# A change to a kernel

A Trainium2 kernel in raw Bass. Each change is traced through the code before it is run; then its result is given, and at the end why.

## The inputs

The reference program's inputs, by name, type and shape:

~~~text
x: float32 [6250, 128]
src: int32 [106250]
dst: int32 [106250]
edge_attr_16: float32 [106250, 16]
edge_attr_3: float32 [106250, 3]
edge_weight: float32 [106250]
edge_weight1: float32 [106250, 1]
L0_gnn_Wq: float32 [128, 128]
L0_gnn_bq: float32 [128]
L0_gnn_Wk: float32 [128, 128]
L0_gnn_bk: float32 [128]
L0_gnn_Wv: float32 [128, 128]
L0_gnn_bv: float32 [128]
L0_gnn_We1: float32 [128, 1]
L0_gnn_be1: float32 [128]
L0_gnn_We2: float32 [8, 128]
L0_gnn_be2: float32 [8]
L0_gnn_Wo: float32 [128, 128]
L0_gnn_bo: float32 [128]
L0_gnn_ln_g: float32 [128]
L0_gnn_ln_b: float32 [128]
L1_gnn_W_l: float32 [128, 128]
L1_gnn_b_l: float32 [128]
L1_gnn_W_r: float32 [128, 128]
L1_gnn_b_r: float32 [128]
L1_gnn_att: float32 [4, 32]
L1_gnn_bias: float32 [128]
L2_gnn_W: float32 [128, 128]
L2_gnn_att_src: float32 [128]
L2_gnn_att_dst: float32 [128]
L2_gnn_bias: float32 [128]
L2_gnn_gamma: float32 [128]
L2_gnn_beta: float32 [128]
L3_gnn_Wr0: float32 [128, 128]
L3_gnn_br0: float32 [128]
L3_gnn_Ws0: float32 [128, 128]
L3_gnn_Wr1: float32 [128, 128]
L3_gnn_br1: float32 [128]
L3_gnn_Ws1: float32 [128, 128]
~~~

## The kernel

This version passes the check below. Parts that the changes do not touch are left out, as marked.

~~~python
from contextlib import ExitStack, contextmanager
import concourse.bass as bass
from concourse import mybir
P = 128
N = 6250
E = 106250
D = 128
NB = 50
NP = NB * P
G = 7
R = 126
W = G * P
T = R * G
# ... lines 14 to 16 left out
CG = 9
NCH = R // CG
CT = CG * G
RING = 19
LAG = 15
# ... lines 22 to 35 left out
class Stage:
# ... lines 37 to 42 left out
    def sb(self, name, shape, dt=F32):
        return self.stack.enter_context(self.nc.sbuf_tensor(f"{self.name}_{name}", shape, dt))
    def ps(self, name, shape, dt=F32):
        return self.stack.enter_context(self.nc.psum_tensor(f"{self.name}_ps_{name}", shape, dt))
# ... lines 47 to 49 left out
        st = Stage(nc, name, stack)
# ... lines 51 to 79 left out
class Order:
    def __init__(self, nc, name, keep, edges, by_tile):
# ... lines 82 to 85 left out
        sb = lambda n, s, dt=F32: edges.enter_context(nc.sbuf_tensor(f"{name}_{n}", s, dt))
        self.base = keep.enter_context(nc.sbuf_tensor(f"{name}_base", [1, R * 8], I32))
        self.rel = keep.enter_context(nc.sbuf_tensor(f"{name}_rel", [P, T], F32))
# ... lines 89 to 103 left out
    sb = lambda n, s, dt=F32: keep.enter_context(nc.sbuf_tensor(f"const_{n}", s, dt))
    c.ident, c.ident_bf = sb("ident", [P, P]), sb("ident_bf", [P, P], BF16)
    c.lane, c.column = sb("lane", [P, 1]), sb("column", [P, P])
    c.before, c.after = sb("before", [P, P]), sb("after", [P, P])
# ... lines 108 to 113 left out
        heads = st.sb("heads", [2, 2, P])
# ... lines 115 to 162 left out
def sort_edges(nc, c, o, key_d, other_d, weight_d, real_d, counts, count_next, weights, spare, turns, x, tables, fold):
    with stage(nc, f"load_{o.name}") as st:
# ... lines 165 to 179 left out
        cleared, hot_ready, hot_used, counted, copied, summed = (
# ... lines 181 to 274 left out
        ps_x, ps_y = ps_sums[:, 0:P], ps_sums[:, P:P + 3 * D]
# ... lines 276 to 446 left out
def sort_and_sum(nc, c, o, key_d, other_d, weight_d, real_d, counts, o0, alpha, spill, acc):
    heads = H0
    with stage(nc, f"place_{o.name}") as st:
# ... lines 450 to 524 left out
        rows = st.sb("rows", [P, 3, G, D])
        msg, hot = st.sb("msg", [P, 2, G, D]), st.sb("hot", [P, 2, G, P])
        ps_sum = st.ps("sum", [P, 2, 8, P])
        rows_in = [st.sem(f"rows_in{s}") for s in range(3)]
        squared, hot_ready, msg_ready, summed, added = (
            st.sem(n) for n in ("squared", "hot_ready", "msg_ready", "summed", "added"))
        n_slots = R + 3
        with nc.Block() as block:
# ... lines 533 to 602 left out
            def _(act):
                def low_one_hot(g):
# ... lines 605 to 607 left out
                    act.activation(lo_t[:, g % 2], low_all[:, g % 2].rearrange("p (j e) -> p j e", e=P), ACT.Square,
                                   bias=c.minus_lane[:, 0:1]).then_inc(low_squared, 1)
                    act.wait_ge(low_squared, g + 1)
                    act.activation(lo_t[:, g % 2], lo_t[:, g % 2], ACT.Relu, bias=c.ones[:, 0:1],
                                   scale=-1.0).then_inc(lo_t_ready, 1)
                def one_hot(w):
                    if w >= 2:
                        act.wait_ge(summed, w - 1)
                    for j in range(G):
                        t = w * G + j
                        act.activation(hot[:, w % 2, j], c.column[:], ACT.Square, bias=o0.rel[:, t:t + 1],
                                       scale=-1.0).then_inc(squared, 1)
                    act.wait_ge(squared, G * (w + 1))
                    act.activation(hot[:, w % 2], hot[:, w % 2], ACT.Relu, bias=c.ones[:, 0:1],
                                   scale=-1.0).then_inc(hot_ready, 1)
# ... lines 623 to 628 left out
            def _(dve):
# ... lines 630 to 666 left out
                def message(w):
                    dve.wait_ge(rows_in[w % 3], 16 * (w // 3 + 1))
                    if w >= 2:
                        dve.wait_ge(summed, w - 1)
                    dve.tensor_tensor(msg[:, w % 2].rearrange("p g (h d) -> p (g h) d", h=heads),
                                      rows[:, w % 3].rearrange("p g (h d) -> p (g h) d", h=heads),
                                      over_tiles(alpha[:, w * G * heads:(w + 1) * G * heads], D // heads),
                                      ALU.mult).then_inc(msg_ready, 1)
# ... lines 675 to 706 left out
def rows_by_group(nc, c, o):
    with stage(nc, f"rows_{o.name}") as st:
        rows = st.sb("rows", [R, W, 4])
        key, rel = st.sb("key", [R, W]), st.sb("rel", [R, W])
# ... lines 711 to 770 left out
def rows_to_columns(nc, c, name, pairs, copies=()):
    with stage(nc, name) as st:
        ps = st.ps("turn", [P, 2, 8, P])
# ... lines 774 to 825 left out
def edge_scores(nc, c, o, name, table, table_w, window, window_w, spill, spill_at, scores, heads, mode, k):
    with stage(nc, name) as st:
        idx = st.sb("idx", [P, SLOTS, G], I32)
        rel = st.sb("rel", [P, SLOTS, G], BF16)
        rows = st.sb("rows", [P, SLOTS, G, table_w])
# ... lines 831 to 834 left out
        ps_rel, ps_x = st.ps("rel", [P, 8, P]), st.ps("x", [P, 8, P])
# ... lines 836 to 854 left out
        with nc.Block() as block:
            @block.scalar
            def _(act):
                def columns_and_windows(i, s):
                    gi = SLOTS * i + s
                    act.wait_ge(consumed, gi + 1)
                    act.copy(rel[:, s], group(o.rel_bf, gi)).then_inc(rel_staged, 1)
                    if bias_mode:
                        act.copy(length[:, s], group(o.weight, gi)).then_inc(len_staged, 1)
# ... lines 864 to 869 left out
                def hidden_layer(i, s):
                    gi = SLOTS * i + s
                    if bias_mode:
                        act.wait_ge(len_spread, gi + 1)
                        act.wait_ge(biased, gi + 1)
                        act.activation(hidden[:], ps_len[:, 0:G, :], ACT.Silu, bias=k["be1"],
                                       scale=k["we1"]).then_inc(hid_ready, 1)
                if bias_mode:
                    act.wait_ge(turn_ready, 1)
                    act.activation(v[:], u[:], ACT.Sin, bias=half_pi[:, 0:1], scale=-two_pi).then_inc(sined, 1)
# ... lines 880 to 898 left out
            def _(sp):
                sp.sem_inc(spill_done, SLOTS)
                with sp.Fori(0, R // SLOTS) as i:
                    for s in range(SLOTS):
                        gi = SLOTS * i + s
                        sp.wait_ge(gathered[s], (16 * G) * (i + 1))
                        sp.dma_start(spill[bass.ds(gi * P, P), :].rearrange("p (g d) -> p g d", g=G),
                                     rows[:, s, :, spill_at:spill_at + D]).then_inc(spilled[s], 16)
# ... lines 907 to 912 left out
            def _(pe):
                def spread_columns(i, s):
                    gi = SLOTS * i + s
                    pe.wait_ge(rel_staged, gi + 1)
                    pe.wait_ge(hot_ready, gi + 1)
# ... lines 918 to 928 left out
                def expand_windows(i, s):
                    gi = SLOTS * i + s
                    pe.wait_ge(hot_ready, gi + 2)
# ... lines 932 to 946 left out
            def _(dve):
                def one_hot(i, s):
                    gi = SLOTS * i + s
                    dve.wait_ge(spread, gi + 1)
                    dve.tensor_scalar(hot_t[:, s], ps_rel[:, 0:G, :], c.lane[:, 0:1], None,
                                      ALU.is_equal).then_inc(hot_ready, 1)
                def score(i, s):
# ... lines 954 to 959 left out
                    if mode == "dot":
                        dve.tensor_tensor(prod[:], ps_x[:, 0:G, :], rows[:, s, :, 0:D], ALU.mult).then_inc(consumed, 1)
# ... lines 962 to 969 left out
                    elif mode == "gat2":
                        dve.tensor_tensor(prod[:], ps_x[:, 0:G, :], rows[:, s], ALU.add).then_inc(consumed, 1)
# ... lines 972 to 978 left out
                    else:
                        dve.tensor_tensor(prod[:], rows[:, s], per_tile(k["att"]), ALU.mult).then_inc(multiplied, 1)
# ... lines 981 to 983 left out
                        dve.tensor_tensor(act_m[:, 0, 0:G], ps_x[:, 0:G, 0], red[:], ALU.add).then_inc(consumed, 1)
# ... lines 985 to 990 left out
                dve.sem_inc(hot_ready, 1)
# ... lines 992 to 1008 left out
def weighted_sum(nc, c, o, name, acc, alpha, heads, spill=None, table=None):
    with stage(nc, name) as st:
        rows = st.sb("rows", [P, SLOTS, G, D])
        hot, msg = st.sb("hot", [P, SLOTS, G, P]), st.sb("msg", [P, SLOTS, G, D])
        idx = st.sb("idx", [P, SLOTS, G], I32)
        ps_sum = st.ps("sum", [P, SLOTS, 8, P])
        per_slot = lambda n: [st.sem(f"{n}{s}") for s in range(SLOTS)]
        loaded, ready, hot_ready, summed = (per_slot(n) for n in ("loaded", "ready", "hot_ready", "summed"))
# ... lines 1017 to 1020 left out
        if spill is not None:
            ps_diff = st.ps("diff", [P, 8, P])
            rel_rows = st.sb("rel_rows", [8, SLOTS, P], BF16)
            differed, rel_loaded, squared = per_slot("differed"), per_slot("rel_loaded"), st.sem("squared")
# ... lines 1025 to 1031 left out
        with nc.Block() as block:
            if spill is not None:
# ... lines 1034 to 1044 left out
                def _(pool):
                    for s in range(SLOTS):
                        pool.sem_inc(ready[s], 1)
                    with pool.Fori(0, R // SLOTS) as i:
                        for s in range(SLOTS):
                            pool.wait_ge(summed[s], i + 1)
# ... lines 1051 to 1056 left out
                def _(act):
                    with act.Fori(0, R // SLOTS) as i:
                        for s in range(SLOTS):
                            gi = SLOTS * i + s
                            act.wait_ge(differed[s], i + 2)
                            act.wait_ge(summed[s], i + 1)
                            act.activation(hot[:, s], ps_diff[:, 0:G, :], ACT.Square).then_inc(squared, 1)
                            act.wait_ge(squared, gi + 2)
                            act.activation(hot[:, s], hot[:, s], ACT.Relu, bias=c.ones[:, 0:1],
                                           scale=-1.0).then_inc(hot_ready[s], 1)
            else:
                @block.scalar
                def _(act):
                    with act.Fori(0, R // SLOTS) as i:
                        for s in range(SLOTS):
                            act.wait_ge(ready[s], i + 1)
                            act.copy(idx[:, s], group(o.other, SLOTS * i + s)).then_inc(idx_staged[s], 1)
# ... lines 1074 to 1085 left out
            def _(dve):
                def gathered_messages(i, s):
                    dve.tensor_tensor(hot[:, s], per_tile(c.column[:]), over_tiles(group(o.rel, SLOTS * i + s), P),
                                      ALU.is_equal).then_inc(hot_ready[s], 1)
# ... lines 1090 to 1096 left out
                def add(i, s, base=None):
                    base = base or first_keys(SLOTS * i + s, 1)
                    dve.wait_ge(summed[s], i + 2)
                    for j in range(G):
# ... lines 1101 to 1105 left out
                        dve.tensor_tensor(at, at, ps_sum[:, s, j, :], ALU.add).then_inc(added[s][j], 1)
# ... lines 1107 to 1124 left out
            def _(pe):
                def differences(i, s):
                    gi = SLOTS * i + s
                    pe.wait_ge(rel_loaded[s], 16 * (i + 1))
                    pe.wait_ge(squared, gi + 1)
# ... lines 1130 to 1133 left out
                def sums(i, s):
                    pe.wait_ge(hot_ready[s], i + 1)
# ... lines 1136 to 1140 left out
                    mm.then_inc(summed[s], 1)
                for s in range(SLOTS):
                    pe.sem_inc(summed[s], 1)
# ... lines 1144 to 1147 left out
                else:
                    for s in range(SLOTS):
                        pe.sem_inc(differed[s], 1)
                    pe.sem_inc(squared, 1)
                    pipelined(pe, R // SLOTS, SLOTS, differences, sums)
def gather_conv(nc, c, o, name, acc, alpha, table, k, unit=None, deep=9, near=3):
    own, nodes, last = k["own"], k["nodes"], k.get("residual") is not None
    UB = 4
# ... lines 1156 to 1163 left out
    with stage(nc, name) as st:
        rows = st.sb("rows", [P, deep, G, D])
        hot, msg = st.sb("hot", [P, near, G, P]), st.sb("msg", [P, near, G, D])
        ps_sum, ps_n = st.ps("sum", [P, near, 8, P]), st.ps("n", [P, 2, UB, P])
# ... lines 1168 to 1177 left out
        fetched = [st.sem(f"fetched{s}") for s in range(deep)]
        hot_ready, msg_ready, summed, added = (st.sem(n) for n in ("hot_ready", "msg_ready", "summed", "added"))
# ... lines 1180 to 1186 left out
        with nc.Block() as block:
            @block.scalar
            def _(act):
                def take_turned(u):
# ... lines 1191 to 1193 left out
                    act.copy(xt[:, 0:size(u)], ps_n[:, 0, 0:size(u)]).then_inc(xt_ready, 1)
                def take_base(u):
                    act.wait_ge(produced, u + 1)
                    act.copy(of(nodes, u), ps_n[:, 1, 0:size(u)]).then_inc(base_ready, 1)
# ... lines 1198 to 1200 left out
                def normalize(u):
# ... lines 1202 to 1208 left out
                    for q in range(size(u)):
                        act.activation(z[:, u % 2, q, :], h[:, u % 2, q, :], ACT.Identity, bias=shift[:, u % 2, q:q + 1],
                                       scale=rs[:, u % 2, q:q + 1]).then_inc(normed, 1)
                flags = o.payload.rearrange("(t p) f -> p t f", p=P)
                for g in range(R + 2):
# ... lines 1214 to 1217 left out
                    if unit is not None and g < R:
                        act.wait_ge(msg_ready, g + 1)
# ... lines 1220 to 1226 left out
            def _(pool):
                for g in range(R):
                    if g >= deep:
                        pool.wait_ge(msg_ready, g - deep + 1)
                    for j in range(G):
# ... lines 1232 to 1235 left out
                        ).then_inc(fetched[g % deep], 16)
# ... lines 1237 to 1251 left out
            def _(dve):
                link = Chain(dve, steps)
                def message(g):
                    n = g % near
                    if g >= near:
                        dve.wait_ge(summed, g - near + 1)
                    dve.tensor_tensor(hot[:, n], per_tile(c.column[:]), over_tiles(group(o.rel, g), P),
                                      ALU.is_equal).then_inc(hot_ready, 1)
                    dve.wait_ge(fetched[g % deep], 16 * G * (g // deep + 1))
                    dve.tensor_tensor(msg[:, n], rows[:, g % deep], over_tiles(group(alpha, g), D),
                                      ALU.mult).then_inc(msg_ready, 1)
                def add(g):
# ... lines 1264 to 1267 left out
                    dve.wait_ge(summed, g + 1)
                    for j in range(G):
                        at = parts[j % 2][:, bass.ds(base[j], P)]
                        dve.wait_ge(added, g * G + (j + 1 if j else 2))
                        dve.tensor_tensor(at, at, ps_sum[:, n, j, :], ALU.add).then_inc(added, 1)
# ... lines 1273 to 1314 left out
            def _(pe):
                def sums(g):
                    pe.wait_ge(hot_ready, g + 1)
                    pe.wait_ge(msg_ready, g + 1)
                    if g >= near:
                        pe.wait_ge(added, (g - near + 1) * G + 2)
                    for j in range(G):
                        mm = pe.matmul(ps_sum[:, g % near, j, :], msg[:, g % near, j, :], hot[:, g % near, j, :],
                                       start=True, stop=True)
                    mm.then_inc(summed, 1)
                def turn_own(u):
                    if u:
                        pe.wait_ge(xt_ready, u)
                    for q in range(size(u)):
                        mm = pe.transpose(ps_n[:, 0, q, :], own[:, units[u][0] + q, :], c.ident[:])
# ... lines 1330 to 1359 left out
def attend(nc, c, o, name, table, table_w, window, window_w, acc, heads, att):
    A, B = (2, 2) if heads == 4 else (1, 1)
    NR = B * CT
    two_sided = att is not None
    C = table_w // heads if two_sided else D // heads
    banks = [(0, 3), (3, 6), (6, G)] if two_sided else [(0, G)]
    nb = len(banks)
    halves = ((0, 4), (4, G))
    last_step = R + LAG + 1
    with stage(nc, name) as st:
        rows = st.sb("rows", [P, RING, G, table_w])
        win = st.sb("win", [P, 3, G, window_w])
# ... lines 1372 to 1379 stand in the diff
        keep, chain_low, state = (st.sb(n, [A, 2, B, 64]) for n in ("keep", "chain_low", "state"))
        carry = st.sb("carry", [A, 2, NR])
# ... lines 1382 to 1393 stand in the diff
        rel_in = [st.sem(f"rel_in{s}") for s in range(2)]
        flags_in = [st.sem(f"flags_in{s}") for s in range(2)]
        (filled, squared_t, squared, hot_t_ready, hot_ready, expanded, mixed, scored, msg_ready, summed, added, cleared,
         steps) = (
            st.sem(n) for n in ("filled", "squared_t", "squared", "hot_t_ready", "hot_ready", "expanded", "mixed", "scored",
                                "msg_ready", "summed", "added", "cleared", "steps"))
        (turned, edges_out, edges_turned, carries_out, carries_turned, factor_spread, fade_ready, exp_in, exp_ready, weighed,
         alpha_turned, alpha_ready) = (
# ... lines 1402 to 1408 stand in the diff
            return n - 1 if left == 0 and 1 <= n <= NCH else None
        with nc.Block() as block:
            @block.gpsimd
# ... lines 1412 to 1418 stand in the diff
                            rows[:, g % RING, j, :], None, table,
                            bass.IndirectOffsetOnAxis(ap=o.other[:, t:t + 1].bitcast(U32), axis=0)
                        ).then_inc(fetched[g % RING], 16)
            @block.sync
            def _(sp):
                for g in range(-1, last_step):
# ... lines 1425 to 1429 left out
                    if 0 <= g < R:
                        _, base = nc.values_load_multi_w_load_instructions(
                            o.base[0:1, g * 8:g * 8 + 8], engines=[sp.engine], min_val=0, max_val=N,
                            skip_runtime_bounds_check_because="keys are node numbers")
                        if g >= 3:
                            sp.wait_ge(expanded, nb * (g - 2))
                        with nc.allow_non_contiguous_dma(reason="a row of one value per node"):
# ... lines 1437 to 1443 stand in the diff
                    n = chunk_at(g + 1, 0)
                    if n is not None:
                        if n >= 2:
                            sp.wait_ge(weighed, n - 1)
                        for b in range(B):
                            sp.dma_start(fl[b * CT:(b + 1) * CT, n % 2].rearrange("r f e -> r (f e)"),
                                         o.flags[n * CT:(n + 1) * CT].rearrange("t f e -> t (f e)")
                                         ).then_inc(flags_in[n % 2], 16)
            @block.tensor
            def _(pe):
# ... lines 1454 to 1460 stand in the diff
                    mm.then_inc(filled, 1)
                def expand(g):
                    pe.wait_ge(hot_t_ready, g + 1)
                    pe.wait_ge(win_in[g % 3], 16 * G * (g // 3 + 1))
                    if two_sided:
                        pe.wait_ge(fetched[g % RING], 16 * G * (g // RING + 1))
                    for b, (j0, j1) in enumerate(banks):
                        if two_sided and g:
                            pe.wait_ge(mixed, nb * (g - 1) + b + 1)
                        if not two_sided and g >= 2:
                            pe.wait_ge(mixed, g - 1)
                        bank = b if two_sided else g % 2
                        for j in range(j0, j1):
                            at = (j - j0) * window_w
                            mm = pe.matmul(ps_x[:, bank, at:at + window_w], hot_t[:, g % 2, j, :], win[:, g % 3, j, :],
                                           start=True, stop=not two_sided)
                            if two_sided:
                                mm = pe.matmul(ps_x[:, bank, at:at + window_w], c.ident[:], rows[:, g % RING, j, :],
                                               start=False, stop=True)
# ... lines 1480 to 1496 stand in the diff
                        mm = pe.transpose(ps_edge[:, m * NR:(m + 1) * NR], at.to_broadcast([NR, A]), c.ident[0:NR, 0:NR])
                    mm.then_inc(turned, 1)
                def turn_edges(n, phase):
                    pe.wait_ge(edges_out, 2 * n + phase + 1)
                    for m in range(2):
                        mm = pe.transpose(ps_edge[:, m * NR:(m + 1) * NR], edge[:, m, :], c.ident[0:NR, 0:NR])
                    mm.then_inc(edges_turned, 1)
                def turn_carries(n, phase):
                    pe.wait_ge(carries_out, 2 * n + phase + 1)
                    for m in range(2):
                        mm = pe.transpose(ps_cr[:, m * A:(m + 1) * A], carry[:, m, :], c.ident[0:A, 0:A])
                    mm.then_inc(carries_turned, 1)
                def spread_factor():
                    for b in range(B):
                        mm = pe.matmul(ps_factor, c.head_rows[0:A, b, :] if heads > 1 else c.ones[0:1, :],
                                       total[:, b:b + 1], start=(b == 0), stop=(b == B - 1))
# ... lines 1513 to 1520 stand in the diff
                    if g < R:
                        expand(g)
                    if k0 is not None:
                        turn_scores(k0)
                    if k1 is not None:
                        turn_edges(k1, 0)
                    if k2 is not None:
# ... lines 1528 to 1534 stand in the diff
                    if k4 is not None:
                        turn_carries(k4, 1)
                        spread_factor()
                    if k5 is not None:
                        turn_alpha(k5)
            @block.scalar
            def _(act):
                def one_hot_t(g):
                    out = hot_t[:, g % 2]
                    act.wait_ge(rel_in[g % 2], 16 * (g // 2 + 1))
                    if g >= 2:
                        act.wait_ge(expanded, nb * (g - 1))
                    act.activation(out, rel_all[:, g % 2, :].rearrange("p (j e) -> p j e", e=P), ACT.Square,
                                   bias=c.minus_lane[:, 0:1]).then_inc(squared_t, 1)
                    act.wait_ge(squared_t, g + 1)
# ... lines 1550 to 1560 stand in the diff
                    act.activation(fade[:], fade[:], ACT.Exp).then_inc(fade_ready, 1)
                    act.wait_ge(exp_in, n + 1)
                    if n:
                        act.wait_ge(alpha_turned, n)
                    act.activation(p[:], mb[:], ACT.Exp).then_inc(exp_ready, 1)
# ... lines 1566 to 1582 stand in the diff
                link = Chain(dve, steps)
                def mix_in(g, b):
                    j0, j1 = banks[b]
                    if g and b == 0:
                        dve.wait_ge(scored, g)
                    dve.wait_ge(expanded, nb * g + b + 1)
                    if two_sided:
                        dve.scalar_tensor_tensor(
                            mix[:, j0:j1], ps_x[:, b, 0:(j1 - j0) * table_w].rearrange("p (j w) -> p j w", w=table_w),
                            0.0, per_tile(att, j1 - j0), ALU.max, ALU.mult).then_inc(mixed, 1)
                    else:
# ... lines 1594 to 1600 stand in the diff
                    if two_sided:
                        dve.tensor_reduce(out, mix[:].rearrange("p j (h c) -> p j h c", h=heads),
# ... lines 1603 to 1616 stand in the diff
                    if not 0 <= g < R:
                        return
                    _, base = nc.values_load_multi_w_load_instructions(
                        o.base[0:1, g * 8:g * 8 + 8], engines=[dve.engine], min_val=0, max_val=N,
                        skip_runtime_bounds_check_because="keys are node numbers")
                    done = added_before(g)
                    if g % CG == 0:
# ... lines 1624 to 1627 left out
                    for j in range(G):
                        if j == halves[0][0] or j == halves[1][0]:
                            dve.wait_ge(summed, 2 * g + (1 if j == 0 else 2))
                        dve.wait_ge(added, done + j)
                        at = acc[:, bass.ds(base[j], P)]
                        dve.tensor_tensor(at, at, ps_sum[:, j, :], ALU.add).then_inc(added, 1)
                        yield
                row_of = lambda a: ps_row[:, a * P:(a + 1) * P]
                def local_max(n):
# ... lines 1637 to 1639 left out
                    for m in range(2):
                        ends = ps_edge[:, m * NR:(m + 1) * NR].rearrange("a (b t) -> a b t", b=B)
                        link(dve.tensor_copy(keep[:, m, :, 1 - m:1 - m + CT], ends))
                    for a in range(A):
# ... lines 1644 to 1651 left out
                def take_edges(n, phase):
                    dve.wait_ge(edges_turned, 2 * n + phase + 1)
                    for m in range(2):
                        ends = ps_edge[:, m * NR:(m + 1) * NR].rearrange("a (b t) -> a b t", b=B)
                        link(dve.tensor_copy(chain[:, phase, m, :, 1 - m:1 - m + CT], ends))
                def chain_scans(phase, how, op0, op1):
# ... lines 1658 to 1662 left out
                    for m in range(2):
                        link(dve.tensor_copy(carry[:, m, :].rearrange("a (b t) -> a b t", b=B), state[:, m, :, m:m + CT]))
# ... lines 1665 to 1672 left out
                def whole_max(n):
                    dve.wait_ge(carries_turned, 2 * n + 1)
                    link(dve.tensor_copy(cr[:].rearrange("r m a -> r (m a)"), ps_cr))
                    for m in range(2):
                        for a in range(A):
                            link(dve.scalar_tensor_tensor(mf[:, a, :], low[:, 2 + m, :], cr[:, m, a:a + 1], mf[:, a, :],
                                                          ALU.add, ALU.max))
                    link(dve.tensor_tensor(mb[:], ps_row.rearrange("r (a e) -> r a e", a=A), mf[:], ALU.subtract))
                    dve.sem_inc(exp_in, 1)
                def local_sum(n):
                    f = fl[:, n % 2]
                    dve.wait_ge(exp_ready, n + 1)
                    for a in range(A):
# ... lines 1686 to 1692 left out
                def carry_sum(n):
# ... lines 1694 to 1700 left out
                    link(dve.tensor_copy(run_sum[:], state[:, 0, :, CT]))
                    dve.sem_inc(carries_out, 1)
                def weights(n):
# ... lines 1704 to 1708 left out
                    for m in range(2):
                        for a in range(A):
# ... lines 1711 to 1713 left out
                    dve.tensor_tensor(p[:], p[:], mf[:], ALU.mult).then_inc(weighed, 1)
                for t, value in ((acc, 0.0), (run_max, -BIG), (run_sum, 0.0), (keep, 0.0)):
                    dve.memset(t[:], value).then_inc(added if t is acc else cleared, 1)
                for phase, value in ((0, -BIG), (1, 0.0)):
                    dve.memset(chain[:, phase], value).then_inc(cleared, 1)
                dve.wait_ge(cleared, 5)
                for g in range(last_step):
# ... lines 1721 to 1727 stand in the diff
                            next(adds, None)
                            mix_in(g, b)
                            next(adds, None)
                    for _ in adds:
# ... lines 1732 to 1747 left out
def segment_softmax(nc, c, o, name, scores, heads, first, spare):
    with stage(nc, name) as st:
# ... lines 1750 to 1760 left out
        ps_row, ps_col, ps_turn = st.ps("row", [P, 512]), st.ps("col", [P, 512]), st.ps("turn", [P, 2, 8, P])
# ... lines 1762 to 1769 left out
        with nc.Block() as block:
            @block.tensor
            def _(pe):
# ... lines 1773 to 1780 left out
                if first:
                    pe.wait_ge(max_in, 1)
                    pe.transpose(ps_row[0:heads, 0:R], col_max[:], c.ident[0:R, 0:R]).then_inc(max_t, 1)
# ... lines 1784 to 1786 left out
                for n in range(n_carry):
                    pe.wait_ge(last_ready, n + 1)
                    pe.transpose(ps_row[0:heads, 0:R], last[:], c.ident[0:R, 0:R]).then_inc(row_turned, 1)
                    pe.wait_ge(row_ready, n + 1)
                    row = chain_row[:, 0:R] if n % 2 == 0 else chain_row[:, 1:R + 1]
                    pe.transpose(ps_col[0:R, 0:heads], row, c.ident[0:heads, 0:heads]).then_inc(col_turned, 1)
# ... lines 1793 to 1801 left out
            def _(act):
                for h in range(heads):
                    act.wait_ge(turned, h + 1)
                    act.copy(e[:, h].rearrange("r (g j) -> r g j", g=G), ps_turn[0:R, h % 2, 0:G, :]).then_inc(copied, 1)
                for h in range(heads):
                    act.wait_ge(exp_in, h + 1)
                    if first:
                        act.activation(e[:, h], e[:, h], ACT.Exp, bias=neg_max[:, h:h + 1]).then_inc(exp_out, 1)
                    else:
                        act.activation(e[:, h], e[:, h], ACT.Exp).then_inc(exp_out, 1)
                for h in range(heads):
                    act.wait_ge(back, h + 1)
                    act.copy(cols[:, :, h, :], ps_turn[:, h % 2, 0:G, 0:R]).then_inc(out, 1)
# ... lines 1815 to 1902 left out
def batch_norm_relu(nc, acc, k):
    with stage(nc, "batch_norm") as st:
        sq = st.sb("sq", [P, N])
        m, scale, ss = st.sb("m", [P, 1]), st.sb("scale", [P, 1]), st.sb("ss", [P, 1])
        steps, centred, squared, scaled, out = (st.sem(n) for n in ("steps", "centred", "squared", "scaled", "out"))
        var_ready, rooted = st.sem("var_ready"), st.sem("rooted")
        a = acc[:, 0:N]
        with nc.Block() as block:
            @block.vector
            def _(dve):
                link = Chain(dve, steps)
                link(dve.tensor_scalar(a, a, k["bias"], None, ALU.add))
# ... lines 1915 to 1918 left out
                dve.wait_ge(squared, 1)
# ... lines 1920 to 1926 left out
            def _(act):
                act.wait_ge(centred, 1)
                act.activation(sq[:], a, ACT.Square, accum_out=ss[:, 0:1]).then_inc(squared, 1)
                act.wait_ge(squared, 1)
                act.wait_ge(var_ready, 1)
                act.activation(scale[:], m[:], ACT.Sqrt).then_inc(rooted, 1)
                act.wait_ge(scaled, 1)
                act.activation(a, a, ACT.Relu, bias=k["beta"], scale=scale[:, 0:1]).then_inc(out, 1)
                act.wait_ge(out, 1)
def node_pass(nc, c, name, acc, x, k, rows_of=None):
    o = rows_of
    two = "g" in k
    bias = k.get("b")
# ... lines 1940 to 1946 left out
    with stage(nc, name) as st:
# ... lines 1948 to 1968 left out
        if o is not None:
            rows = st.sb("rows", [R, W, 4])
            rel, rel_ones = st.sb("rel", [R, W]), st.sb("rel_ones", [R, 8, P], BF16)
# ... lines 1972 to 1974 left out
            before, after = st.sb("before", [R, G]), st.sb("after", [R, G])
# ... lines 1976 to 1984 left out
        with nc.Block() as block:
# ... lines 1986 to 2072 left out
            def _(act):
# ... lines 2074 to 2076 left out
                def normalize(l, m, dst, src, done):
                    act.wait_ge(shift_ready[l], m + 1)
                    for q in range(CB):
                        act.activation(dst[:, q, :], src[:, q, :], ACT.Identity, bias=shift[:, l, m % 2, q:q + 1],
                                       scale=rs[:, l, m % 2, q:q + 1]).then_inc(done, 1)
                def turned_back(m):
# ... lines 2083 to 2085 left out
                    act.copy(xt[:, m % 2], ps_t[:, 0:CB, :]).then_inc(xt_ready, 1)
                def columns(n):
                    act.wait_ge(rows_turned, n + 1)
                    to = (o.other[:, 0:T], o.weight[:], o.rel[:])[n]
                    act.copy(to.rearrange("p (r g) -> p g r", g=G), ps_t[:, 0:G, 0:R]).then_inc(columns_ready, 1)
# ... lines 2091 to 2118 left out
            if bias is not None:
                @block.gpsimd
                def _(pool):
                    def with_bias(m):
                        if m >= 2:
                            pool.wait_ge(used, m - 1)
                        pool.tensor_tensor(xb[:, m % 2], of(m), per_tile(bias, CB), ALU.add).then_inc(xb_ready, 1)
# ... lines 2126 to 2143 left out
            def _(dve):
# ... lines 2145 to 2183 left out
                def starts_of_tiles():
# ... lines 2185 to 2192 left out
                    dve.tensor_copy(flat[:], rel[:]).then_inc(flat_ready, 1)
# ... lines 2194 to 2239 left out
def gnn_kernel(nc, out, x_in, src, dst, length, edge_weight, real, p):
    with ExitStack() as keep:
        sb = lambda n, s, dt=F32: keep.enter_context(nc.sbuf_tensor(n, s, dt))
# ... lines 2243 to 2256 left out
        with ExitStack() as first_layer:
# ... lines 2258 to 2261 left out
            with ExitStack() as sums:
                scores = sums.enter_context(nc.sbuf_tensor("scores", [P, T * H0], F32))
                with ExitStack() as edges:
# ... lines 2265 to 2273 left out
                    column = lambda v: v.rearrange("(d o) -> d o", o=1)
# ... lines 2275 to 2337 left out
    nothing = np.zeros(EP - E, np.float32)
# ... lines 2339 to 2358 left out
~~~

## The check

Each version is built for the chip and then run in the instruction-level simulator with its race detector on. The run must end, and the outputs must be finite and agree with the reference within bounds. A version can fail by a data race, a semaphore race, a deadlock, NaN or inf, wrong values, a read of memory that it has not written, or a refusal by the build. The simulator fills memory that was never written with NaN and refuses most reads of bytes that still belong to an earlier tile. The race detector takes semaphore waits and drains, with what follows from them, as order. Queue order serves between TensorE's matmuls and transposes, except in the row-tile case below; on another engine it does not order a compute instruction's write after an earlier compute instruction's read, whatever the distance. It also counts as data races, when nothing orders them, two engines on one PSUM bank and 32-partition quadrant, reads included; two matmuls from different row tiles of one tiling mode into one bank and quadrant; and two Pool instructions in which different Q7 cores both read or both write the same 16 partitions, the cores being counted from each operand's start partition. A wait on an engine's compute instruction covers its earlier compute instructions. Most reads of SBUF or PSUM bytes last written under another tensor's name are refused, padding included.

## Change 1, to the kernel above

~~~diff
--- before.py
+++ after.py
@@ -1372,8 +1372,11 @@
         rel_all, rel8 = st.sb("rel_all", [P, 2, W], BF16), st.sb("rel8", [8, 3, P], BF16)
         hot_t, hot = st.sb("hot_t", [P, 2, G, P]), st.sb("hot", [P, 2, G, P])
         mix, red = st.sb("mix", [P, G, table_w]), st.sb("red", [P, G])
-        msg = st.sb("msg", [P, 2, G, D])
-        sc, alpha = st.sb("sc", [P, 2, CT * heads]), st.sb("alpha", [P, 2, CT * heads])
+        sc = st.sb("sc", [P, 2, CT * heads])
+        if two_sided:
+            msg = st.sb("msg", [P, 2, G, D])
+        else:
+            alpha = st.sb("alpha", [P, 2, CT * heads])
         fl, low = st.sb("fl", [NR, 2, 4, P]), st.sb("low", [NR, 4, P])
         mf, mb, p = (st.sb(n, [NR, A, P]) for n in ("mf", "mb", "p"))
         edge, cr = st.sb("edge", [NR, 2, A]), st.sb("cr", [NR, 2, A])
@@ -1382,12 +1385,16 @@
         chain = st.sb("chain", [A, 2, 2, B, 64])
         run_max, run_sum, fade, total = (st.sb(n, [A, B]) for n in ("run_max", "run_sum", "fade", "total"))
         factor = st.sb("factor", [P, 1])
-        ps_d, ps_sum = st.ps("d", [P, 8, P]), st.ps("sum", [P, 8, P])
+        if two_sided:
+            ps_al = st.ps("alpha", [P, 2, 512])
+        else:
+            ps_d = st.ps("d", [P, 8, P])
+        ps_sum = st.ps("sum", [P, 8, P])
         ps_x, ps_s = st.ps("x", [P, 3, 512]), st.ps("s", [P, 512])
         ps_row = ps_s[0:NR, 0:A * P]
         ps_edge = ps_s[0:A, 256:256 + 2 * NR]
         ps_cr = ps_s[0:NR, 508:508 + 2 * A]
-        ps_alpha = ps_s[:, 0:A * NR]
+        ps_alpha = lambda n: ps_al[:, n % 2, 0:A * NR] if two_sided else ps_s[:, 0:A * NR]
         ps_factor = ps_s[:, 0:1]
         fetched = [st.sem(f"fetched{s}") for s in range(RING)]
         win_in, rel8_in = ([st.sem(f"{n}{s}") for s in range(3)] for n in ("win_in", "rel8_in"))
@@ -1402,7 +1409,7 @@
             st.sem(n) for n in ("turned", "edges_out", "edges_turned", "carries_out", "carries_turned", "factor_spread",
                                 "fade_ready", "exp_in", "exp_ready", "weighed", "alpha_turned", "alpha_ready"))
         by_head = lambda t, n: t[:, n].rearrange("p (a r) -> p a r", a=A)
-        of_group = lambda t, g: t[:, (g // CG) % 2].rearrange("p (h t) -> p t h", h=heads)[:, (g % CG) * G:(g % CG + 1) * G, :]
+        of_group = lambda t, g: t.rearrange("p (h t) -> p t h", h=heads)[:, (g % CG) * G:(g % CG + 1) * G, :]
         added_before = lambda g: 1 + g * G + (g + CG - 1) // CG
         def chunk_at(g, k):
             n, left = divmod(g - k, CG)
@@ -1412,7 +1419,10 @@
             def _(pool):
                 for g in range(R):
                     if g >= RING:
-                        pool.wait_ge(msg_ready, g - RING + 1)
+                        if two_sided:
+                            pool.wait_ge(msg_ready, g - RING + 1)
+                        else:
+                            pool.wait_ge(summed, 2 * (g - RING + 1))
                     for j in range(G):
                         t = g * G + j
                         pool.indirect_dma_start(
@@ -1437,7 +1447,7 @@
                             for j in range(G):
                                 sp.dma_start(win[:, g % 3, j, :], window[bass.ds(base[j], P), :]).then_inc(win_in[g % 3], 16)
                     d = g - LAG + 1
-                    if 0 <= d < R:
+                    if not two_sided and 0 <= d < R:
                         if d >= 3:
                             sp.wait_ge(filled, d - 2)
                         sp.dma_start(rel8[:, d % 3, :], o.rel_rows[d]).then_inc(rel8_in[d % 3], 16)
@@ -1454,7 +1464,7 @@
                 def fill_d(g):
                     pe.wait_ge(rel8_in[g % 3], 16 * (g // 3 + 1))
                     if g:
-                        pe.wait_ge(squared, g)
+                        pe.wait_ge(hot_ready, g)
                     for g0, g1 in ((0, 4), (4, G)):
                         mm = pe.matmul(ps_d[:, g0:g1, :], rel8[:, g % 3, :], c.minus_pick[:, g0:g1, :],
                                        start=True, stop=True)
@@ -1480,17 +1490,21 @@
                         mm.then_inc(expanded, 1)
                 def sums(g):
                     pe.wait_ge(hot_ready, g + 1)
-                    pe.wait_ge(msg_ready, g + 1)
+                    if two_sided:
+                        pe.wait_ge(msg_ready, g + 1)
+                    else:
+                        pe.wait_ge(fetched[g % RING], 16 * G * (g // RING + 1))
                     for j0, j1 in halves:
                         pe.wait_ge(added, added_before(g) - (G - j1 if g else 0))
                         for j in range(j0, j1):
-                            mm = pe.matmul(ps_sum[:, j, :], msg[:, g % 2, j, :], hot[:, g % 2, j, :], start=True, stop=True)
+                            what = msg[:, g % 2, j, :] if two_sided else rows[:, g % RING, j, 0:D]
+                            mm = pe.matmul(ps_sum[:, j, :], what, hot[:, g % 2, j, :], start=True, stop=True)
                         mm.then_inc(summed, 1)
                 def turn_scores(n):
                     pe.wait_ge(scored, (n + 1) * CG)
                     pe.wait_ge(flags_in[n % 2], 16 * B * (n // 2 + 1))
                     if n:
-                        pe.wait_ge(alpha_ready, n)
+                        pe.wait_ge(weighed if two_sided else alpha_ready, n)
                     for a in range(A):
                         pe.transpose(ps_row[:, a * P:(a + 1) * P], by_head(sc, n % 2)[:, a], c.ident[:])
                     for m, at in ((0, fl[:, n % 2, 2, P - 1:P]), (1, fl[:, n % 2, 3, 0:1])):
@@ -1513,8 +1527,10 @@
                     mm.then_inc(factor_spread, 1)
                 def turn_alpha(n):
                     pe.wait_ge(weighed, n + 1)
+                    if two_sided and n >= 2:
+                        pe.wait_ge(msg_ready, (n - 1) * CG)
                     for a in range(A):
-                        mm = pe.transpose(ps_alpha[:, a * NR:(a + 1) * NR], p[:, a, :], c.ident[0:NR, 0:NR])
+                        mm = pe.transpose(ps_alpha(n)[:, a * NR:(a + 1) * NR], p[:, a, :], c.ident[0:NR, 0:NR])
                     mm.then_inc(alpha_turned, 1)
                 for g in range(last_step):
                     k0, k1, k2, k3, k4, k5 = (chunk_at(g, k) for k in range(6))
@@ -1528,7 +1544,7 @@
                         turn_carries(k2, 0)
                     if 0 <= g - LAG < R:
                         sums(g - LAG)
-                    if 0 <= g - LAG + 1 < R:
+                    if not two_sided and 0 <= g - LAG + 1 < R:
                         fill_d(g - LAG + 1)
                     if k3 is not None:
                         turn_edges(k3, 1)
@@ -1550,11 +1566,13 @@
                     act.activation(out, out, ACT.Relu, bias=c.ones[:, 0:1], scale=-1.0).then_inc(hot_t_ready, 1)
                 def one_hot(g):
                     out = hot[:, g % 2]
-                    act.wait_ge(filled, g + 1)
                     if g >= 2:
                         act.wait_ge(summed, 2 * (g - 1))
-                    act.activation(out, ps_d[:, 0:G, :], ACT.Square).then_inc(squared, 1)
-                    act.wait_ge(squared, g + 1)
+                    for j in range(G):
+                        t = g * G + j
+                        act.activation(out[:, j, :], c.column[:], ACT.Square, bias=o.rel[:, t:t + 1],
+                                       scale=-1.0).then_inc(squared, 1)
+                    act.wait_ge(squared, G * (g + 1))
                     act.activation(out, out, ACT.Relu, bias=c.ones[:, 0:1], scale=-1.0).then_inc(hot_ready, 1)
                 def exponents(n):
                     act.wait_ge(carries_out, 2 * n + 1)
@@ -1566,17 +1584,17 @@
                 def alpha_back(n):
                     act.wait_ge(alpha_turned, n + 1)
                     if n >= 2:
-                        act.wait_ge(msg_ready, (n - 1) * CG)
-                    act.copy(alpha[:, n % 2], ps_alpha).then_inc(alpha_ready, 1)
+                        act.wait_ge(hot_ready, (n - 1) * CG)
+                    act.copy(alpha[:, n % 2], ps_alpha(n)).then_inc(alpha_ready, 1)
                 one_hot_t(0)
                 for g in range(last_step):
                     if chunk_at(g, 3) is not None:
                         exponents(chunk_at(g, 3))
-                    if chunk_at(g, 6) is not None:
+                    if not two_sided and chunk_at(g, 6) is not None:
                         alpha_back(chunk_at(g, 6))
                     if g + 1 < R:
                         one_hot_t(g + 1)
-                    if 0 <= g - LAG + 1 < R:
+                    if two_sided and 0 <= g - LAG + 1 < R:
                         one_hot(g - LAG + 1)
             @block.vector
             def _(dve):
@@ -1594,7 +1612,7 @@
                         dve.wait_ge(fetched[g % RING], 16 * G * (g // RING + 1))
                         dve.tensor_tensor(red[:], ps_x[:, g % 2, 0:G], rows[:, g % RING, :, D], ALU.add).then_inc(mixed, 1)
                 def score(g):
-                    out = of_group(sc, g)
+                    out = of_group(sc[:, (g // CG) % 2], g)
                     if g % CG == 0 and g >= 2 * CG:
                         dve.wait_ge(turned, g // CG - 1)
                     dve.wait_ge(mixed, nb * (g + 1))
@@ -1603,14 +1621,22 @@
                                           AX.X, ALU.add).then_inc(scored, 1)
                     else:
                         dve.scalar_tensor_tensor(out[:, :, 0], red[:], 0.2, red[:], ALU.mult, ALU.max).then_inc(scored, 1)
+                def weighted_hot(g):
+                    dve.wait_ge(alpha_ready, g // CG + 1)
+                    dve.wait_ge(filled, g + 1)
+                    if g >= 2:
+                        dve.wait_ge(summed, 2 * (g - 1))
+                    w = of_group(alpha[:, (g // CG) % 2], g)
+                    for j in range(G):
+                        ins = dve.tensor_scalar(hot[:, g % 2, j, :], ps_d[:, j, :], 0.0, w[:, j, :], ALU.is_equal, ALU.mult)
+                    ins.then_inc(hot_ready, 1)
                 def message(g):
-                    n = g // CG
-                    dve.wait_ge(alpha_ready, n + 1)
+                    dve.wait_ge(alpha_turned, g // CG + 1)
                     dve.wait_ge(fetched[g % RING], 16 * G * (g // RING + 1))
                     if g >= 2:
                         dve.wait_ge(summed, 2 * (g - 1))
                     r = rows[:, g % RING, :, 0:heads * C].rearrange("p g (h d) -> p g h d", h=heads)[:, :, :, 0:D // heads]
-                    w = of_group(alpha, g).rearrange("p g (h o) -> p g h o", o=1).to_broadcast([P, G, heads, D // heads])
+                    w = of_group(ps_alpha(g // CG), g).rearrange("p g (h o) -> p g h o", o=1).to_broadcast([P, G, heads, D // heads])
                     dve.tensor_tensor(msg[:, g % 2].rearrange("p g (h d) -> p g h d", h=heads), r, w,
                                       ALU.mult).then_inc(msg_ready, 1)
                 def additions(g):
@@ -1721,7 +1747,7 @@
                     k0, k1, k2, k3, k4, k5 = (chunk_at(g, k) for k in range(6))
                     adds = additions(g - LAG - 1)
                     if 0 <= g - LAG < R:
-                        message(g - LAG)
+                        (message if two_sided else weighted_hot)(g - LAG)
                     next(adds, None)
                     if g < R:
                         for b in range(nb):
~~~

### Trace

1. Hunks in order.
 - Tiles: `msg` only when two_sided, `alpha` only otherwise.
 - PSUM: `ps_al` [P,2,512] replaces `ps_d` when two_sided. `ps_alpha` becomes a function of n.
 - `of_group` now takes an already-sliced tensor.
 - Pool: the one-sided ring waits on `summed`.
 - SP: `rel8` loads are one-sided only.
 - `fill_d` waits on `hot_ready`, not `squared`.
 - `sums`: one-sided takes `rows[..., 0:D]` as stationary and waits on `fetched`.
 - `turn_scores`: two_sided waits on `weighed`. `turn_alpha`: adds a `msg_ready` wait and writes `ps_alpha(n)`.
 - `fill_d` calls are one-sided only.
 - ACT: `one_hot` is built from `c.column` and `o.rel`, two_sided only. `alpha_back` is one-sided only and waits on `hot_ready`.
 - DVE: new `weighted_hot` (one-sided). `message` (two_sided) reads alpha from PSUM.

2. Space. Two_sided PSUM: `ps_al` 2 banks, `ps_sum` 2, `ps_x` 3, `ps_s` 1, which is 8 of 8. One-sided: `ps_d` 2 + 2 + 3 + 1 = 8. SBUF only shrinks: two_sided loses `alpha`, one-sided loses `msg`. With heads 4, NR = 126 and A*NR = 252 columns, inside one 512-column bank. Fits.

3. Names in the absent branch. `ps_d` is used by `fill_d` and `weighted_hot`, neither called when two_sided. `alpha` is used by `alpha_back` and `weighted_hot`, also not called. `msg` appears in `message` and in `what = msg[...] if two_sided else rows[...]`, which evaluates only the chosen side. `ps_al` sits behind the same conditional inside the lambda. No unbound name on the printed lines. `alpha_ready` no longer rises when two_sided. Its printed waiters are `weighted_hot` and the one-sided arm of `turn_scores`; the left-out DVE lines cannot be inspected.

4. Two_sided: the two banks of `ps_al`. `turn_alpha(0)` (PE step 14) writes bank 0 and `turn_alpha(1)` (step 23) bank 1. `turn_alpha(2)` (step 32) returns to bank 0 and waits `msg_ready` >= 9, so messages 0 to 8 have finished reading it. Last, n = 13 waits 108 and chunk 11 ends at group 107. Between these, does DVE share a bank with PE? Messages of chunk n read bank n%2 only after `alpha_turned` >= n+1, carried by the last of the A transposes, while PE writes the other bank. The Trainium skill's PSUM page makes collision a matter of bank and quadrant, so the bank split suffices.
 Can this wait stall? `message(8)` is in DVE step 23, well before PE step 32, and needs only `summed` from earlier PE steps. It moves.

5. Two_sided `message` operands: `r` is in SBUF, `w` in PSUM, output in SBUF. One PSUM tensor input is within what the PSUM page allows. `of_group(ps_alpha(g // CG), g)` splits 252 columns into 4 by 63 and takes 7, giving [P,7,4], broadcast as before. For g = 10: chunk 1, bank 1, positions 7 to 13. Right indices.

6. Reuse of `ps_s` when two_sided. `turn_scores(n)` waits `weighed` >= n, raised by the last instruction of `weights(n-1)`. Who reads `ps_s`? DVE, for row, edges and carries; the factor's reader is in left-out lines. ACT's `exponents` reads only `fade` and `mb`, both SBUF. Since alpha has left this bank, no ACT reader remains, and the wait covers DVE's earlier reads. PE has in fact already passed that value in `turn_alpha(n-1)`. `p` is still protected by `alpha_turned` in `exponents`.

7. Two_sided `one_hot`. Seven Squares compute (rel - column)^2 with bias `o.rel[:, t:t+1]`, each raising `squared`; Relu waits 7*(g+1). g=0 waits 7, g=60 waits 427, g=125 waits 882. This is the same form as `sort_and_sum`. The slot is freed by `summed` >= 2*(g-1), so `sums(g-2)` is complete. The ACT own-queue read-after-write has its semaphore. Was `o.rel` written under that name? `node_pass` copies into `o.rel[:]` for its `rows_of` order, and `gather_conv` reads it through `group(o.rel, g)`; the calls that pick the order for `attend` are left out. The layout [P, T] with t = g*G + j matches `o.other[:, t:t+1]`, and `o.rel` is kept across stages.
 Progress: ACT step g waits for `sums(g-16)`, PE step g-1, whose `expand(g-1)` needs `one_hot_t(g-1)` from ACT step g-2. No cycle.

8. One-sided `weighted_hot`. `hot = (ps_d == 0) * alpha`, then `rows.T @ hot`. The old result was (rows*alpha).T @ one_hot, so the sum is algebraically the same. The old test was Relu(1 - d^2) with d a difference of node positions, so exact zero marks the same entries. Heads is 1 here, since `score` fills only `out[:, :, 0]`; `w[:, j, :]` is [P,1] fp32 in SBUF, a legal pointer scalar beside an immediate. `ps_d` is the only PSUM input.

9. One-sided order on `ps_d` and `hot`. `fill_d(g)` waits `hot_ready` >= g, raised by the last of seven DVE reads of group g-1, which covers the six before it. DVE waits `filled` >= g+1. `hot[:, g % 2]` waits `summed` >= 2*(g-1), so both halves of g-2 are done. Loop: PE step 14 does `fill_d(0)`; DVE step 15 does `weighted_hot(0)`, raising `hot_ready` to 1; PE step 15 runs `sums(0)`, then `fill_d(1)` with `hot_ready` >= 1. At the last, `fill_d(125)` is PE step 139 and `weighted_hot(125)` DVE step 140. No circular wait.

10. One-sided alpha. `alpha_back(0)` is ACT step 15, after `turn_alpha(0)` at PE step 14. DVE step 15 waits for it, and ACT at that point needs nothing from DVE step 15. `alpha_back(2)` at step 33 waits `hot_ready` >= 9, met by DVE step 23; it covers all reads of slot 0. `turn_scores(n)` still waits `alpha_ready` >= n, so ACT is out of `ps_s`.

11. One-sided `rows` ring. Readers are DVE `mix_in` (column D) and PE `sums`. Pool for g = 19 waits `summed` >= 2, so both halves of `sums(0)` are done. Does that also order DVE's `mix_in(0)`? `sums(0)` waited `hot_ready` >= 1, raised by `weighted_hot(0)` at DVE step 15, later on DVE than `mix_in(0)` at step 0. A wait on an engine's compute instruction covers its earlier compute instructions, so the chain holds. Stall: gather 19 is needed at DVE step 19, while `sums(0)` is PE step 15. Enough slack. `fetched` counts 112*(g//19 + 1) match 7 gathers of 16.

12. SP: `rel8` loads keep their `filled` >= d-2 wait and run only where `fill_d` consumes them. With both gated by the same condition no wait is orphaned.

13. Weighing: no fault follows from the printed lines. The riskiest new access is one-sided Pool overwriting `rows` with only `summed` as guard, closed by `pe.wait_ge(hot_ready, g + 1)` standing after `mix_in` in DVE order. Next is `message` reading `ps_al`, closed by `pe.wait_ge(msg_ready, (n - 1) * CG)`. What remains open is left-out code: the filling of `o.rel` for this order and any hidden wait on `alpha_ready`. The forecast is a pass.

Verdict before the run: it passes the check (chance of passing: 84 in 100).

### Result

The version passed the check. It also gave the right result on a Trainium2 chip.

## Why change 1 passed

A near version failed with a data race:

~~~text
PsumBankConflict: PSUM bank conflict (core 0): PE WRITE(attend1_ps_x) and the earlier DVE READ(attend1_ps_x) both use PSUM bank 6, partitions 0-31, and nothing orders them: the earlier instruction is DVE instruction #6124 and engine PE is only synchronized with DVE instructions through #6122.
Prior Instruction I-41276 : DVE TensorTensor wait:S[attend1_fetched0]>=112 out=[dt.float32@attend1_msg_set:[[1792, 128], [1, 896]]] in=[dt.float32@attend1_rows_set:[[18088, 128], [34, 28], [1, 32]], dt.float32@attend1_ps_x_set+1160:[[1536, 128], [1, 7], [63, 4], [0, 32]]] op=AluOpType.mult  update:S[attend1_msg_ready]++1
[cut]
~~~

From that version to this one (the hunks that bear on the fault; 4 others are left out):

~~~diff
--- before.py
+++ after.py
@@ -1386,10 +1386,14 @@
         run_max, run_sum, fade, total = (st.sb(n, [A, B]) for n in ("run_max", "run_sum", "fade", "total"))
         factor = st.sb("factor", [P, 1])
-        ps_d, ps_sum = st.ps("d", [P, 8, P]), st.ps("sum", [P, 8, P])
+        if two_sided:
+            ps_al = st.ps("alpha", [P, 2, 512])
+        else:
+            ps_d = st.ps("d", [P, 8, P])
+        ps_sum = st.ps("sum", [P, 8, P])
         ps_x, ps_s = st.ps("x", [P, 3, 512]), st.ps("s", [P, 512])
         ps_row = ps_s[0:NR, 0:A * P]
         ps_edge = ps_s[0:A, 256:256 + 2 * NR]
         ps_cr = ps_s[0:NR, 508:508 + 2 * A]
-        ps_alpha = ps_x[:, 2, window_w:window_w + A * NR] if two_sided else ps_s[:, 0:A * NR]
+        ps_alpha = lambda n: ps_al[:, n % 2, 0:A * NR] if two_sided else ps_s[:, 0:A * NR]
         ps_factor = ps_s[:, 0:1]
         fetched = [st.sem(f"fetched{s}") for s in range(RING)]
@@ -1524,8 +1528,8 @@
                 def turn_alpha(n):
                     pe.wait_ge(weighed, n + 1)
-                    if two_sided and n:
-                        pe.wait_ge(msg_ready, n * CG)
+                    if two_sided and n >= 2:
+                        pe.wait_ge(msg_ready, (n - 1) * CG)
                     for a in range(A):
-                        mm = pe.transpose(ps_alpha[:, a * NR:(a + 1) * NR], p[:, a, :], c.ident[0:NR, 0:NR])
+                        mm = pe.transpose(ps_alpha(n)[:, a * NR:(a + 1) * NR], p[:, a, :], c.ident[0:NR, 0:NR])
                     mm.then_inc(alpha_turned, 1)
                 for g in range(last_step):
@@ -1563,9 +1567,11 @@
                 def one_hot(g):
                     out = hot[:, g % 2]
-                    act.wait_ge(filled, g + 1)
                     if g >= 2:
                         act.wait_ge(summed, 2 * (g - 1))
-                    act.activation(out, ps_d[:, 0:G, :], ACT.Square).then_inc(squared, 1)
-                    act.wait_ge(squared, g + 1)
+                    for j in range(G):
+                        t = g * G + j
+                        act.activation(out[:, j, :], c.column[:], ACT.Square, bias=o.rel[:, t:t + 1],
+                                       scale=-1.0).then_inc(squared, 1)
+                    act.wait_ge(squared, G * (g + 1))
                     act.activation(out, out, ACT.Relu, bias=c.ones[:, 0:1], scale=-1.0).then_inc(hot_ready, 1)
                 def exponents(n):
@@ -1631,5 +1637,5 @@
                         dve.wait_ge(summed, 2 * (g - 1))
                     r = rows[:, g % RING, :, 0:heads * C].rearrange("p g (h d) -> p g h d", h=heads)[:, :, :, 0:D // heads]
-                    w = of_group(ps_alpha, g).rearrange("p g (h o) -> p g h o", o=1).to_broadcast([P, G, heads, D // heads])
+                    w = of_group(ps_alpha(g // CG), g).rearrange("p g (h o) -> p g h o", o=1).to_broadcast([P, G, heads, D // heads])
                     dve.tensor_tensor(msg[:, g % 2].rearrange("p g (h d) -> p g h d", h=heads), r, w,
                                       ALU.mult).then_inc(msg_ready, 1)
~~~

`message(g)` now reads alpha straight from PSUM, so PE must not write that bank meanwhile. What keeps this right is `ps_al = st.ps("alpha", [P, 2, 512])`: two banks that only `turn_alpha` writes. Chunk n uses bank n % 2, and `pe.wait_ge(msg_ready, (n - 1) * CG)` makes chunk 2 wait for messages 0 to 8.

In the near version alpha was `ps_x[:, 2, window_w:window_w + A * NR]`. The message's offset 1160 is 2*512 + 136, inside `ps_x` bank 2, which `expand` also fills for j = 6. The DVE read waits `fetched0` >= 112 and writes the first message slot, so it is `message(0)`, DVE step 15. The PE write is cut; likely it is `expand(15)`, whose bank-2 wait is `mixed` >= 45, raised by `mix_in(14, 2)`, before `message(0)`. Columns are disjoint, but the deciding rule, from the message and the PSUM page, counts bank and quadrant.

Two spare banks exist only because the two-sided `one_hot` now uses `c.column` and `o.rel`, so `ps_d` goes: 2 + 2 + 3 + 1 = 8. With `ps_d` kept the total would be 10 (not run).

The trace in hindsight. Steps 2 and 4 decided it: alpha has banks of its own within the eight, and `turn_alpha` is held back by `msg_ready`. Step 4 names `turn_alpha` alone as PE writer and never contrasts it with `expand`, the likely writer in the near failure; its claim still holds.

No step's conclusion is false. Step 4's "needs only `summed`" is too narrow: `message(8)` also waits `alpha_turned` >= 1, from PE step 14, and `fetched` for group 8, which Pool issues without a wait, so the point stands. Recounted: 252 columns, chunk 11 ending at group 107, `squared` at 7, 427 and 882, `fill_d(125)` at PE step 139.

Step 7 left open who fills `o.rel` for this order, and step 3 any hidden `alpha_ready` waiter. Both rested on left-out lines; the pass settles them for the simulator, and the right result on the chip agrees.

To carry over. When a Vector read is moved from an SBUF copy to the PSUM source, list every TensorE writer of that bank, other columns included, and check that waits order each write with the new read, before or after it, or that it uses another bank or quadrant.
